# A change to a kernel

A Trainium2 kernel in raw Bass. Each change is traced through the code before it is run; then its result is given, and at the end why.

## The inputs

The reference program's inputs, by name, type and shape:

~~~text
x: float32 [2, 2048, 512]
cond_8: float32 [2, 8]
L0_cond_weight: float32 [8, 512, 512]
L0_cond_mask: float32 [512, 512]
L0_cond_bias: float32 [512]
L0_ffn_w_gate: float32 [2048, 512]
L0_ffn_w_up: float32 [2048, 512]
L0_ffn_w_down: float32 [512, 2048]
~~~

## The kernel

This version passes the check below. Parts that the changes do not touch are left out, as marked.

~~~python
from contextlib import ExitStack
import concourse.bass as bass
from concourse import mybir
F32 = mybir.dt.float32
BF16 = mybir.dt.bfloat16
F16 = mybir.dt.float16
ALU = mybir.AluOpType
ACT = mybir.ActivationFunctionType
AX = mybir.AxisListType
P = 128
BATCH, SEQ, HID, INNER, G = 2, 2048, 512, 2048, 8
TILES = BATCH * SEQ // P
HALF = TILES // BATCH
KH = HID // P
CH = INNER // 512
# ... lines 16 to 21 left out
XSLOTS = 8
LATE = TILES - 2
# ... lines 24 to 28 left out
PAIR_END = LATE // 2
COND_C = 6
SUM_BANK = (7, 7, 7)
ROUND = 12582912.0
QMAX = 127.0
FLOOR = 1e-5
GATE, UP, MIX = 4, 0, 6
GA, GB, LAST = (4, 6, 0), (5, 7, 3), (6, 7, UP)
DOWN, UDOWN = 2, 3
GFIRST = 3
GROUPS = HALF - GFIRST
GSTEP = 2 * GFIRST
USTEP = 10
UFIRST = (USTEP - GSTEP) // 2
# ... lines 43 to 45 left out
NB = HID // 2
def cond_bank(t):
    return t % 8 if t < PLAIN or t >= LATE else 2 * ((t // 2 - 7) % 3) + t % 2
def tiles_read(t):
    return t + 1 if t < PLAIN else PLAIN + t - LATE + 1
def apart(j):
    return isinstance(j, int) and (j < UDOWN or j == PAIRS - 1)
def down_places(j):
    if apart(j):
        return (DOWN, slice(0, HID // 2)), (DOWN + 1 if j < UDOWN else GB[0], slice(0, HID // 2))
    return (DOWN, slice(0, HID // 2)), (DOWN, slice(HID // 2, HID))
def pair_banks(r):
    return cond_bank(2 * r), cond_bank(2 * r + 1)
KB = KI // 2
QBUF = 4
LOOP = range(3, 7)
def build(nc, xT, x, y_col, wcond, mask, bias, w_gate, w_up, w_down, out):
    with ExitStack() as ctx:
        def sb(name, shape, dt):
            return ctx.enter_context(nc.sbuf_tensor(name, shape, dt))
        def sem(name):
            return ctx.enter_context(nc.semaphore(name))
        tern_gate = sb("tern_gate", [P, CH, KH, 512], F16)
        tern_up = sb("tern_up", [P, CH, KH, 512], F16)
        tern_down = sb("tern_down", [P, KI, HID], F16)
        mask_sb = tern_down[:, :, :].rearrange("p a n -> p (a n)").bitcast(F32).rearrange("p (b k n) -> p b k n", b=BATCH, k=KH)
        w_bot = sb("w_bot", [P, BATCH, KH, HID], F32)
        qT = sb("qT", [P, TILES, KH, P], F16)
        xT_sb = sb("xT_sb", [P, XSLOTS, KH, P], F32)
        wc = sb("wc", [P, KH, BLOCKS, HID], F32)
# ... lines 76 to 81 left out
        prod = area[:, 0:4096].rearrange("p (b n) -> p b n", b=2)
        qsum = area[:, 4096:6144].bitcast(F16).rearrange("p (i k n) -> p i k n", i=4, k=KB)
        q2 = area[:, 6144:7168].bitcast(F16)
# ... lines 85 to 95 left out
        ushared = post[:, 3584:4096]
# ... lines 97 to 101 left out
        bias_sb = sb("bias_sb", [P, HID], F32)
# ... lines 103 to 113 left out
        h_unit = sb("h_unit", [P, TILES], F32)
        gate_unit = sb("gate_unit", [P, TILES], F32)
        up_step = sb("up_step", [P, TILES], F32)
        out_unit = sb("out_unit", [P, TILES], F32)
        step_inv = sb("step_inv", [P, TILES], F32)
        p_floor = sb("p_floor", [P, TILES], F32)
# ... lines 120 to 122 left out
        p_scale = sb("p_scale", [P, 2], F32)
# ... lines 124 to 130 left out
        ps = ctx.enter_context(nc.psum_tensor("ps", [P, 8, 512], F32))
        s_small = sem("s_small")
        s_bias = sem("s_bias")
        s_mask = [[sem(f"s_mask{b}_{k}") for k in range(KH)] for b in range(BATCH)]
        s_wc = [[sem(f"s_wc{k}_{i}") for i in range(4)] for k in range(KH)]
# ... lines 136 to 138 left out
        s_q2T = [sem(f"s_q2T{i}") for i in range(2)]
# ... lines 140 to 180 left out
        prod_ready = sem("prod_ready")
        part_ready = sem("part_ready")
        p_col = sem("p_col")
# ... lines 184 to 186 left out
        even_rounded = sem("even_rounded")
# ... lines 188 to 190 left out
        up_half_psum = sem("up_half_psum")
# ... lines 192 to 197 left out
        gc22_done = [sem(f"gc22_done{q}") for q in range(3)]
        gsilu_ready = [sem(f"gsilu_ready{q}") for q in range(2)]
# ... lines 200 to 208 left out
        s_xtail = sem("s_xtail")
        s_last = sem("s_last")
        q2_ready = [sem(f"q2_ready{i}") for i in range(2)]
        down_psum = sem("down_psum")
        result_ready = sem("result_ready")
# ... lines 214 to 220 stand in the diff
                   tern_down[:, :].rearrange("p (a k) n -> p a (k n)", a=PIECES).bitcast(BF16)]
        terns = [tern_gate[:, :].rearrange("p c k n -> p c (k n)"), tern_up[:, :].rearrange("p c k n -> p c (k n)"),
                 tern_down[:, :].rearrange("p (a k) n -> p a (k n)", a=PIECES)]
        def pair_shared(r):
            return shared0[:, r % 2] if 2 * r < HALF else cond_shared_sb[:, r % 2]
        block = ctx.enter_context(nc.Block())
        @block.sync
        def _(sp):
# ... lines 229 to 254 left out
            sp.dma_start(bias_sb[:, :], bias.partition_broadcast(P)).then_inc(s_bias, 16)
# ... lines 256 to 258 left out
            for k in range(KH):
# ... lines 260 to 269 left out
            sp.wait_ge(mix_psum, 2 * KH)
# ... lines 271 to 300 left out
            def transpose_q2(t):
                if t >= QBUF:
                    sp.wait_ge(down_psum, 7 * ((t - QBUF) // 2 + 1))
                for half in range(2):
                    sp.wait_ge(q2_ready[half], t + 1)
                    sp.dma_start_transpose(q2T[:, t % QBUF, KB * half:KB * half + KB, :],
                                           q2[:, 1024 * half:1024 * half + 1024]).then_inc(s_q2T[half], 16)
            def store(t):
                par = t % 2
                sp.wait_ge(result_ready, t + 1)
                sp.dma_start(out[t], result[:, par]).then_inc(s_store[par], 16)
# ... lines 312 to 324 stand in the diff
                    for q in range(QSLOTS):
                        sp.wait_ge(s_qT[q], 16 * (TILES // QSLOTS))
                    for i in range(2):
                        sp.dma_start(x_tail[:, i], x[LATE + i]).then_inc(s_xtail, 16)
            transpose_q2(TILES - 1)
            store(LATE - 2)
            sp.wait_ge(last_ready, 1)
            sp.dma_start(out[LATE], h_sb[:, 0]).then_inc(s_last, 16)
            for half in range(2):
                cut = slice(NB * half, NB * half + NB)
                sp.wait_ge(last_ready, 2 + half)
                sp.dma_start(out[LATE + 1][:, cut], h_sb[:, 1, cut]).then_inc(s_last, 16)
# ... lines 337 to 340 left out
        def _(pool):
# ... lines 342 to 346 left out
            def combine_gate(q):
                combos, done = gcombo[q], gcombo_ready[q]
                pool.wait_ge(tern_done, PIECES)
                pool.wait_ge(cond_psum, LATE - 2 if q == 0 else LATE)
# ... lines 351 to 359 left out
            def combine_cond(b):
# ... lines 361 to 363 left out
                pool.wait_ge((w_bot0_ready, w_bot1_ready)[b], KH)
# ... lines 365 to 370 left out
            def apply_mask(k):
                pool.wait_ge(half_merged, 2 * k + 2)
                pool.wait_ge(s_mask[1][k], 16)
                nc.gpsimd.tensor_tensor(w_bot[:, 1, k], w_bot[:, 1, k], mask_sb[:, 1, k], ALU.mult).then_inc(w_bot1_ready, 1)
            def scale_piece(m, a):
                pool.wait_ge(mean_step, 3 * (m + 1))
                nc.gpsimd.tensor_scalar(raws[m][:, a], raws[m][:, a], w_inv[:, m:m + 1], ROUND, ALU.mult, ALU.add
                                        ).then_inc(scaled, 1)
            def pair_sum(r, i):
# ... lines 380 to 389 left out
                in0, in1, op = ((a21, a22, ALU.add), (sums[:, 0], a11, ALU.subtract), (a11, a21, ALU.subtract),
# ... lines 391 to 399 left out
            for k in range(KH):
# ... lines 401 to 425 left out
            def unit_of(t):
                pool.wait_ge(p_col, 3 * t + 1)
                nc.gpsimd.tensor_scalar(out_unit[:, t:t + 1], p_max[:, t % 2:t % 2 + 1], up_step[:, t:t + 1], w_mean[:, 2:3],
                                        ALU.mult, ALU.mult).then_inc(unit_done, 1)
            def finish_first(j):
# ... lines 431 to 433 left out
                nc.gpsimd.tensor_tensor(result[:, 0], result[:, 0], x_res[:, 0], ALU.add).then_inc(result_ready, 1)
            def scale_c22(j):
                pool.wait_ge(c22_done, j + 1)
                nc.gpsimd.tensor_scalar(result[:, 1, NB:HID], result[:, 1, NB:HID], out_unit[:, 2 * j + 1:2 * j + 2], 1.0,
                                        ALU.mult, ALU.mult).then_inc(c22_scaled, 1)
            def finish_second(j):
# ... lines 440 to 442 left out
                nc.gpsimd.tensor_tensor(result[:, 1], result[:, 1], x_res[:, 1], ALU.add).then_inc(result_ready, 1)
            def add_tiles(g, i):
                t0, t1, b = GSTEP + 2 * g, GSTEP + 2 * g + 1, g % 2
                a11, a12, a21, a22 = qT[:, t0, 0:2], qT[:, t0, 2:4], qT[:, t1, 0:2], qT[:, t1, 2:4]
                if i == 0:
                    if g == 0:
                        pool.wait_ge(cond_psum, TILES)
                        for q in range(QSLOTS):
                            pool.wait_ge(s_qT[q], 16 * ((LATE - 1 - q) // QSLOTS + 1))
                    if g == GROUPS - 1:
                        for q in range(QSLOTS):
                            pool.wait_ge(s_qT[q], 16 * (TILES // QSLOTS))
# ... lines 455 to 461 left out
                in0, in1, op = ((a21, a22, ALU.add), (gsum[:, b, 0], a11, ALU.subtract), (a11, a21, ALU.subtract),
                                (a12, gsum[:, b, 1], ALU.subtract))[i]
                nc.gpsimd.tensor_tensor(gsum[:, b, i], in0, in1, op).then_inc(gsum_ready, 1)
            def combine_up(k):
                b11, b12, b21, b22 = tern_up[:, 0, k], tern_up[:, 2, k], tern_up[:, 0, 2 + k], tern_up[:, 2, 2 + k]
                if k == 0:
                    pool.wait_ge(prod_ready, 4 * GSTEP)
# ... lines 469 to 476 left out
                b0 = 2 * j % QBUF
                pool.wait_ge(sum_ready, 2 * j + 2)
                pool.wait_ge(down_psum, 7 * j - 2)
                nc.gpsimd.tensor_tensor(qsum[:, 3], q2T[:, b0, KB:KI], qsum[:, 1], ALU.subtract).then_inc(sum3_ready, 1)
            def second_sum(j):
# ... lines 482 to 508 stand in the diff
                        add_tiles((t - GSTEP + 2) // 2, 0)
                        add_tiles((t - GSTEP + 2) // 2, 1)
                    if t >= 4:
                        finish_first((t - 4) // 2)
                else:
# ... lines 514 to 519 left out
                        finish_second((t - 5) // 2)
                if t in (GSTEP, GSTEP + 1):
                    combine_up(t - GSTEP)
                unit_of(t)
                if t == 1:
                    combine_gate(1)
# ... lines 526 to 534 stand in the diff
                finish_second((t - 5) // 2)
                unit_of(t)
                second_sum((t - 3) // 2)
                if t + 1 < TILES - 2:
                    add_tiles((t - GSTEP + 3) // 2, 0)
                    add_tiles((t - GSTEP + 3) // 2, 1)
# ... lines 541 to 549 stand in the diff
            scale_c22(PAIRS - 1)
            finish_second(PAIRS - 1)
        @block.scalar
        def _(act):
            def abs_sum_piece(m, a):
                act.wait_ge(s_raw[m][a], 16)
                if m == 2 and a == 0:
                    act.wait_ge(w_bot1_ready, KH)
# ... lines 558 to 560 left out
            def cond_convert(t):
# ... lines 562 to 564 left out
                nc.scalar.activation(q_sb[:, q], h_sb[:, slot], ACT.Copy, bias=-ROUND).then_inc(q_ready, 1)
            def cond_round(t):
                slot = t % HSLOTS
                act.wait_ge(h_col, 3 * t + 3)
                nc.scalar.activation(h_sb[:, slot], h_sb[:, slot], ACT.Copy, bias=ROUND, scale=h_inv[:, slot:slot + 1]
# ... lines 570 to 572 left out
            def seed_bias(r):
# ... lines 574 to 578 left out
                nc.scalar.activation(ps[:, pair_banks(r)[1], 0:NB], bias_sb[:, 0:NB], ACT.Copy).then_inc(cond_seeded, 1)
            def copy_first(r):
# ... lines 581 to 584 left out
                nc.scalar.activation(ps[:, b0, 0:NB], ps[:, b1, 0:NB], ACT.Copy).then_inc(cond_copied, 1)
            def scale_down(a):
                act.wait_ge(mean_step, 9)
                nc.scalar.activation(raws[2][:, a], raws[2][:, a], ACT.Copy, bias=ROUND, scale=w_inv[:, 2:3]).then_inc(scaled_down, 1)
            def pair_round(r, i):
# ... lines 590 to 592 left out
                nc.scalar.activation(h_sb[:, t % HSLOTS], ps[:, pair_banks(r)[i]], ACT.Copy, bias=ROUND, scale=h_inv[:, c:c + 1]
# ... lines 594 to 600 left out
            def silu_chunk(s, i):
# ... lines 602 to 605 left out
                if n >= 2:
                    act.wait_ge(prod_ready, n - 1)
                bank = (GATE, GATE + 1)[i % 2] if s < GSTEP - 1 else GB[i % 2]
                nc.scalar.activation(silu[:, n % 2], ps[:, bank], ACT.Silu, scale=unit_column(s)).then_inc(silu_ready, 1)
            def copy_gshared(g, q):
                act.wait_ge(group_psum[q], 7 * g + 1)
                if g > 0:
                    act.wait_ge(gc22_done[q], g)
                nc.scalar.activation(gshared[:, q], ps[:, GA[q]], ACT.Copy).then_inc(gshared_copied[q], 1)
            def copy_ushared(n):
                act.wait_ge(group_psum[2], 7 * n + 1)
                if n > 0:
                    act.wait_ge(gc22_done[2], n)
# ... lines 619 to 625 stand in the diff
                if g == 0:
                    act.wait_ge(silu_ready, 4 * GSTEP)
                nc.scalar.activation(ps[:, GB[q]], ps[:, GA[q]], ACT.Copy).then_inc(gseed_copied[q], 1)
            def silu_block(g, q, i):
                s = GSTEP + 2 * g
# ... lines 631 to 634 left out
                else:
                    act.wait_ge(gc22_done[q], g + 1)
                if g > 0 or i >= 2:
                    act.wait_ge(prod_ready, 4 * s + q + (-3, -1, 1, 3)[i])
                source = (ps[:, GB[q]], ps[:, GB[q]], ps[:, GA[q]], gc22[:, q])[i]
                nc.scalar.activation(gsilu[:, q, i % 2], source, ACT.Silu, scale=unit_column(s + i // 2)
                                     ).then_inc(gsilu_ready[q], 1)
            def round_tile(t, par):
# ... lines 643 to 652 stand in the diff
                else:
                    act.wait_ge(last_rounded, half + 1)
                if t > 0:
                    act.wait_ge(s_q2T[half], 16 * t)
                nc.scalar.activation(q2[:, 1024 * half:1024 * half + 1024], prod[:, par, 1024 * half:1024 * half + 1024],
                                     ACT.Copy, bias=-ROUND).then_inc(q2_ready[half], 1)
            def copy_shared(j):
# ... lines 660 to 662 left out
                bank, cut = down_places(j)[1]
                nc.scalar.activation(shared, ps[:, bank, cut], ACT.Copy).then_inc(shared_copied, 1)
            def copy_seed(j):
                act.wait_ge(down_psum, 7 * j + 2)
                act.wait_ge(shared_copied, j + 1)
                (abank, acut), (bank, cut) = down_places(j)
                nc.scalar.activation(ps[:, bank, cut], ps[:, abank, acut], ACT.Copy).then_inc(seed_copied, 1)
            def scale_c11(j):
# ... lines 671 to 674 left out
                bank, cut = down_places(j)[1]
                nc.scalar.activation(result[:, 0, 0:NB], ps[:, bank, cut], ACT.Copy, scale=out_unit[:, 2 * j:2 * j + 1]
                                     ).then_inc(c11_out, 1)
            def scale_c12(j):
# ... lines 679 to 682 left out
                bank, cut = down_places(j)[1]
                nc.scalar.activation(result[:, 0, NB:HID], ps[:, bank, cut], ACT.Copy, scale=out_unit[:, 2 * j:2 * j + 1]
                                     ).then_inc(c12_out, 1)
            def scale_c21(j):
# ... lines 687 to 690 left out
                nc.scalar.activation(result[:, 1, 0:NB], ps[:, DOWN, 0:NB], ACT.Copy, scale=out_unit[:, 2 * j + 1:2 * j + 2]
                                     ).then_inc(c21_out, 1)
            def odd_step(s):
                j = (s - 3) // 2 if s >= 3 else None
                g = (s - GSTEP) // 2 if s >= GSTEP else None
                nxt = (s + 1 - GSTEP) // 2 if GSTEP - 1 <= s < TILES - 1 else None
# ... lines 697 to 720 left out
                if s < GSTEP - 1:
                    convert(s - 1, 0, 0)
                    silu_chunk(s, 3)
                    convert(s - 1, 0, 1)
                    if j is not None:
                        copy_seed(j)
                else:
                    copy_seed(j)
                    convert(s - 1, 0, 0)
                if s == 1:
                    cond_round(LATE)
            def even_step(s):
# ... lines 733 to 744 left out
                if g is not None:
                    convert(s - 2, 0, 1)
# ... lines 747 to 754 left out
                if s > 0:
                    convert(s - 1, 1, 0)
                if j is not None:
                    scale_c12(j)
                if s > 0:
                    convert(s - 1, 1, 1)
                if g is None:
                    silu_chunk(s, 3)
                if s == 2:
                    cond_round(LATE + 1)
            def odd_half_step(s):
                j, g, nxt = (s - 3) // 2, (s - GSTEP) // 2, (s + 1 - GSTEP) // 2
                for i in (2, 3):
                    for q in range(2):
                        silu_block(g, q, i)
                scale_c21(j - 1)
# ... lines 771 to 776 stand in the diff
                copy_useed(nxt - UFIRST)
                copy_seed(j)
            def last_step():
                for i in (2, 3):
# ... lines 781 to 788 stand in the diff
                for q in range(2):
                    silu_block(g, q, 0)
                round_tile(s - 1, 1)
                scale_c11(j)
                for q in range(2):
                    silu_block(g, q, 1)
                convert(s - 1, 1, 0)
                convert(s - 1, 1, 1)
                scale_c12(j)
            for i in range(4):
                nc.scalar.dma_start(wc[:, 0, 2 * i:2 * i + 2], wcond[0, :, 2 * i:2 * i + 2]).then_inc(s_wc[0][i], 16)
            act.wait_ge(s_small, 16)
            nc.scalar.activation(warm[:, :], y_sb[:, 0:1], ACT.Silu)
            act.wait_ge(half_ready, 1)
            for k in range(KH):
                act.wait_ge(mix_psum, 2 * k + 1)
                for b in range(BATCH):
                    nc.scalar.activation(w_bot[:, b, k], ps[:, MIX], ACT.Copy, scale=half_on[:, b:b + 1]
# ... lines 807 to 845 left out
            for s in range(0, USTEP, 2):
                even_step(s)
                if s + 1 < USTEP - 1:
                    odd_step(s + 1)
            for s in range(USTEP - 1, TILES - 2, 2):
# ... lines 851 to 854 left out
            for half in range(2):
                convert(TILES - 1, 1, half)
            scale_c12(PAIRS - 1)
            scale_c21(PAIRS - 1)
            act.wait_ge(result_ready, LATE)
            nc.scalar.dma_start(out[LATE - 1], result[:, 1]).then_inc(s_store[1], 16)
        @block.vector
        def _(dve):
            def mix_weights():
                dve.wait_ge(ident_ready, 1)
                nc.vector.tensor_reduce(fold[:, :], ident[:, :].rearrange("p (g m) -> p m g", m=T16), AX.X, ALU.add
                                        ).then_inc(fold_ready, 1)
                nc.vector.tensor_reduce(half_on[:, :], ident[:, :].rearrange("p (c h m) -> p h c m", h=2, m=T16), AX.XY,
                                        ALU.add).then_inc(half_ready, 1)
                dve.wait_ge(s_small, 16)
                dve.wait_ge(fold_ready, 1)
                for i, b in enumerate((0, 1, 0)):
                    nc.vector.tensor_scalar(mix_w[:, T16 * i:T16 * i + T16], fold[:, :], y_sb[:, b:b + 1], None, ALU.mult
                                            ).then_inc(mix_w_ready, 1)
                dve.wait_ge(half_ready, 1)
            def merge_halves(k):
                for b in range(BATCH):
                    dve.wait_ge(mix_psum, 2 * k + 2)
                    dve.wait_ge(half_copied, 2 * k + b + 1)
                    nc.vector.scalar_tensor_tensor(out=w_bot[:, b, k], in0=ps[:, MIX + 1], scalar=half_on[:, 1 - b:2 - b],
                                                   in1=w_bot[:, b, k], op0=ALU.mult, op1=ALU.add).then_inc(half_merged, 1)
                    if b == 0:
                        apply_mask(k)
            def apply_mask(k):
                dve.wait_ge(half_merged, 2 * k + 1)
                dve.wait_ge(s_mask[0][k], 16)
                nc.vector.tensor_tensor(w_bot[:, 0, k], w_bot[:, 0, k], mask_sb[:, 0, k], ALU.mult).then_inc(w_bot0_ready, 1)
            def weight_mean(m):
                dve.wait_ge(abs_all_done, m + 1)
                nc.vector.tensor_reduce(w_mean[:, 3:4], ps[:, SUM_BANK[m], 0:PIECES], AX.X, ALU.add).then_inc(mean_step, 1)
                dve.wait_ge(mean_step, 3 * m + 1)
                nc.vector.tensor_scalar(w_mean[:, m:m + 1], w_mean[:, 3:4], 1.0 / (HID * INNER), FLOOR, ALU.mult, ALU.max
# ... lines 892 to 894 left out
            def ternary_piece(m, a):
# ... lines 896 to 900 left out
                nc.vector.tensor_scalar(terns[m][:, a], raws[m][:, a], -ROUND, 1.0, ALU.add, ALU.min).then_inc(clipped, 1)
                dve.wait_ge(clipped, n + 1)
                nc.vector.tensor_scalar(terns[m][:, a], terns[m][:, a], -1.0, None, ALU.max).then_inc(tern_done, 1)
            def cond_tile(t):
# ... lines 905 to 908 left out
                nc.vector.tensor_tensor(h_sb[:, slot], ps[:, cond_bank(t)], bias_sb[:, :], ALU.add).then_inc(h_ready, 1)
# ... lines 910 to 913 left out
                nc.vector.tensor_scalar(h_unit[:, t:t + 1], h_max[:, slot:slot + 1], FLOOR, 1.0 / QMAX, ALU.max, ALU.mult
# ... lines 915 to 917 left out
            def bias_difference():
                dve.wait_ge(s_bias, 16)
                nc.vector.tensor_tensor(bias_diff[:, :], bias_sb[:, NB:HID], bias_sb[:, 0:NB], ALU.subtract
                                        ).then_inc(bias_diff_ready, 1)
            def pair_share(r):
                dve.wait_ge(bias_diff_ready, 1)
                if r == PAIR0:
                    dve.wait_ge(w_bot1_ready, KH)
                dve.wait_ge(cond_shared, r - PAIR0 + 1)
                nc.vector.tensor_tensor(pair_shared(r), ps[:, COND_C, 0:NB], bias_diff[:, :], ALU.add
                                        ).then_inc(cond_shared_out, 1)
            def pair_seed(r):
# ... lines 930 to 932 left out
                nc.vector.tensor_tensor(ps[:, b0, NB:HID], ps[:, b1, 0:NB], pair_shared(r), ALU.add).then_inc(cond_summed, 1)
            def pair_c22(r):
# ... lines 935 to 937 left out
                nc.vector.tensor_tensor(ps[:, b1, NB:HID], ps[:, b1, 0:NB], pair_shared(r), ALU.add).then_inc(cond_c22, 1)
            def pair_largest(r):
# ... lines 940 to 946 left out
                for i in range(2):
                    nc.vector.tensor_scalar(h_unit[:, 2 * r + i:2 * r + i + 1], h_max[:, c + i:c + i + 1], FLOOR, 1.0 / QMAX,
                                            ALU.max, ALU.mult).then_inc(h_col, 1)
                dve.wait_ge(h_col, 6 * r + 4)
                nc.vector.reciprocal(h_inv[:, c:c + 2], h_unit[:, 2 * r:2 * r + 2]).then_inc(h_col, 2)
            def unit_step(half, i):
                cut = slice(HALF * half, HALF * half + HALF)
                if i == 0:
                    dve.wait_ge(mean_step, 6)
                    dve.wait_ge(h_col, 3 * HALF * (half + 1))
                    nc.vector.tensor_scalar(gate_unit[:, cut], h_unit[:, cut], w_mean[:, 0:1], None, ALU.mult
                                            ).then_inc(units_ready, 1)
                if i == 1:
                    nc.vector.tensor_scalar(up_step[:, cut], h_unit[:, cut], w_mean[:, 1:2], 1.0 / QMAX, ALU.mult, ALU.mult
                                            ).then_inc(units_ready, 1)
                if i == 2:
                    dve.wait_ge(units_ready, 4 * half + 2)
                    nc.vector.reciprocal(step_inv[:, cut], up_step[:, cut]).then_inc(units_ready, 1)
                if i == 3:
                    dve.wait_ge(units_ready, 4 * half + 3)
                    nc.vector.tensor_scalar(p_floor[:, cut], step_inv[:, cut], FLOOR / QMAX, None, ALU.mult
# ... lines 968 to 970 left out
            def add_blocks(j, i, b0, b1):
# ... lines 972 to 974 left out
                if i == 0:
                    for half in range(2):
                        dve.wait_ge(s_q2T[half], 32 * j + 32)
# ... lines 978 to 981 left out
                in0, in1, op = ((a21, a22, ALU.add), (qsum[:, 0], a11, ALU.subtract), (a11, a21, ALU.subtract),
# ... lines 983 to 985 left out
            def sum_seed(j):
# ... lines 987 to 989 left out
                bank, cut = down_places(j)[1]
                nc.vector.tensor_tensor(ps[:, bank, cut], ps[:, DOWN, 0:NB], shared, ALU.add).then_inc(seed_summed, 1)
            def sum_c22(j):
# ... lines 993 to 996 left out
                nc.vector.tensor_tensor(result[:, 1, NB:HID], ps[:, DOWN, 0:NB], shared, ALU.add).then_inc(c22_done, 1)
            def finish_last(i, c=None):
# ... lines 999 to 1002 left out
                dve.wait_ge(unit_done, TILES)
                nc.vector.scalar_tensor_tensor(out=h_sb[:, i, lo:hi], in0=ps[:, bank, 0:hi - lo], scalar=column(out_unit, LATE + i),
                                               in1=x_tail[:, i, lo:hi], op0=ALU.mult, op1=ALU.add).then_inc(last_ready, 1)
            def product(s, par, i, g=None, n=None):
# ... lines 1007 to 1009 left out
                else:
                    dve.wait_ge(gsilu_ready[i % 2], 4 * g + 2 * par + i // 2 + 1)
                    source = gsilu[:, i % 2, i // 2]
                up = ps[:, GB[2] if isinstance(s, int) and s == USTEP - 1 and i == 2 else UP + i % 2]
                if n is None:
                    dve.wait_ge(up_psum, 4 * s + i + 1)
                elif i % 2 == 1:
                    dve.wait_ge(up_half_psum, 2 * s + i // 2 + 1 - 2 * USTEP)
                    if isinstance(s, int) and s == TILES - 1 and i == 3:
# ... lines 1019 to 1025 stand in the diff
                if i % 2 == 0 and not (isinstance(s, int) and s < 2):
                    dve.wait_ge(q2_ready[i // 2], s - 1)
                nc.vector.tensor_tensor(prod[:, par, 512 * i:512 * i + 512], up, source, ALU.mult
                                        ).then_inc(prod_ready, 1)
            def sum_gseed(g, q):
                dve.wait_ge(group_psum[q], 7 * g + 4)
                dve.wait_ge(gshared_copied[q], g + 1)
                dve.wait_ge(gsilu_ready[q], 4 * g + 1)
                nc.vector.tensor_tensor(ps[:, GB[q]], ps[:, GA[q]], gshared[:, q], ALU.add).then_inc(gseed_summed[q], 1)
            def sum_gc22(g, q):
                first = isinstance(g, int) and g == 0
                dve.wait_ge(group_psum[q], 7 * g + 5)
                if not first:
                    dve.wait_ge(gsilu_ready[q], 4 * g)
                nc.vector.tensor_tensor(gc22[:, q], ps[:, GA[q]], gshared[:, q], ALU.add).then_inc(gc22_done[q], 1)
            def sum_useed(n):
                dve.wait_ge(group_psum[2], 7 * n + 4)
                dve.wait_ge(gshared_copied[2], n + 1)
                dve.wait_ge(prod_ready, 8 * n + 4 * USTEP + 1)
# ... lines 1045 to 1051 stand in the diff
                                        ).then_inc(part_ready, 2)
            def largest(s, par, i, lo, hi):
                dve.wait_ge(prod_ready, 4 * s + hi)
                nc.vector.tensor_reduce(p_part[:, par, i:i + 1], prod[:, par, 512 * lo:512 * hi], AX.X, ALU.max,
                                        apply_absolute_value=True).then_inc(part_ready, 1)
            def step(s, par, late=None, j=None, b0=0, g=None):
# ... lines 1058 to 1065 left out
                last = isinstance(s, int) and s == TILES - 1
# ... lines 1067 to 1072 left out
                if j is not None and par == 1:
                    add_blocks(j, 1, b0, b1)
                    if not (isinstance(s, int) and s == USTEP - 1):
# ... lines 1076 to 1093 left out
            def half_step(s, par, j, b0, g, n):
                last = isinstance(s, int) and s == TILES - 1
# ... lines 1096 to 1106 left out
                    product(s, par, 2, g, n)
                if par == 1:
                    add_blocks(j, 1, b0, b0 + 1)
                else:
                    sum_seed(j)
# ... lines 1112 to 1120 stand in the diff
                if par == 0:
                    sum_c22(j)
                    largest(s, par, 1, 2, 4)
                elif last:
                    largest(s, par, 1, 3, 4)
# ... lines 1126 to 1128 left out
            def find_scale(s, par, two=True):
# ... lines 1130 to 1132 left out
                nc.vector.tensor_scalar(p_max[:, par:par + 1], p_part[:, par, 0:1], p_part[:, par, 1:2] if two else column(p_floor, s),
                                        column(p_floor, s), ALU.max, ALU.max).then_inc(p_col, 1)
                dve.wait_ge(p_col, 3 * s + 1)
                nc.vector.reciprocal(p_inv[:, par:par + 1], p_max[:, par:par + 1]).then_inc(p_col, 1)
                dve.wait_ge(p_col, 3 * s + 2)
                nc.vector.tensor_scalar(p_scale[:, par:par + 1], p_inv[:, par:par + 1], QMAX, None, ALU.mult
                                        ).then_inc(p_col, 1)
            def round_last():
                dve.wait_ge(p_col, 3 * TILES)
                for half in range(2):
                    cut = prod[:, 1, 1024 * half:1024 * half + 1024]
                    nc.vector.tensor_scalar(cut, cut, p_scale[:, 1:2], ROUND, ALU.mult, ALU.add).then_inc(last_rounded, 1)
            mix_weights()
            for k in range(KH):
# ... lines 1147 to 1180 left out
            step(1, 1, LATE)
            step(2, 0, LATE + 1)
            step(3, 1, j=0, b0=0)
            for s in range(4, USTEP):
                step(s, s % 2, j=(s - 4 + s % 2) // 2, b0=(s - 4 + s % 2) % QBUF,
                     g=(s - GSTEP) // 2 if s >= GSTEP else None)
                if s < 8:
                    unit_step(1, s - 4)
                if s == 7:
# ... lines 1190 to 1196 stand in the diff
                half_step(4 * u + 3, 1, 2 * u, 0, 2 * u + 1 - GFIRST, 2 * u + 1 - USTEP // 2)
            for s in range(4 * LOOP[-1] + 4, TILES):
                half_step(s, s % 2, (s - 4 + s % 2) // 2, (s - 4 + s % 2) % QBUF, (s - GSTEP) // 2, (s - USTEP) // 2)
            round_last()
            add_blocks(PAIRS - 1, 3, (LATE - 2) % QBUF, (LATE - 1) % QBUF)
            sum_seed(PAIRS - 1)
            add_blocks(PAIRS - 1, 2, (LATE - 2) % QBUF, (LATE - 1) % QBUF)
# ... lines 1204 to 1208 left out
        def _(pe):
            def cond_products(t, ks):
                for k in ks:
                    ins = nc.tensor.matmul(ps[:, cond_bank(t)], xT_sb[:, t % XSLOTS, k], w_bot[:, t // HALF, k],
                                           start=(k == 0), stop=(k == KH - 1))
                    if k == KH - 1:
                        ins.then_inc(cond_psum, 1)
            def mix_products(k):
# ... lines 1217 to 1219 left out
                for half in range(2):
                    for c in range(4):
                        if half == 0:
                            pe.wait_ge(s_wc[k][c], 16)
                        ins = nc.tensor.matmul(ps[32 * c:32 * c + 32, MIX + half], mix_w[:, T16 * half:T16 * half + 32],
                                               wc[:, k, 2 * c + half], start=True, stop=True)
                    ins.then_inc(mix_psum, 1)
# ... lines 1227 to 1232 left out
            def tile_of(t, k):
                return qT[:, t, k] if isinstance(t, int) else qT[:, bass.ds(t, 1), k].rearrange("p a n -> p (a n)")
            def gate_chunk(s, i):
# ... lines 1236 to 1238 left out
                if s == GSTEP - 1:
                    bank = GB[i % 2]
                    if i == 0:
                        pe.wait_ge(silu_ready, 4 * s)
                    if i == 1:
                        pe.wait_ge(h_ready, tiles_read(TILES - 1))
                for k in range(KH):
                    ins = nc.tensor.matmul(ps[:, bank], tile_of(s, k), tern_gate[:, i, k], start=(k == 0), stop=(k == KH - 1))
                ins.then_inc(gate_psum, 1)
            def up_chunk(s, i):
                if not (isinstance(s, int) and s == 0 and i < 2):
                    pe.wait_ge(prod_ready, 4 * s + i - 1)
                bank = UP + i % 2
                if isinstance(s, int) and s == USTEP - 1 and i == 2:
                    bank = GB[2]
                    pe.wait_ge(c12_out, UDOWN)
                for k in range(KH):
                    ins = nc.tensor.matmul(ps[:, bank], tile_of(s, k), tern_up[:, i, k], start=(k == 0), stop=(k == KH - 1))
                ins.then_inc(up_psum, 1)
            def half_chunk(s, i):
                final = isinstance(s, int) and s == TILES - 1 and i == 3
                pe.wait_ge(prod_ready, 4 * s - 1 if final else 4 * s + i - 1)
                for k in range(KH):
                    ins = nc.tensor.matmul(ps[:, GB[2] if final else UP + 1], tile_of(s, k), tern_up[:, i, k], start=(k == 0), stop=(k == KH - 1))
                ins.then_inc(up_half_psum, 1)
            def chunk(s, i):
                gate_chunk(s, i)
                up_chunk(s, i)
            def group_product(g, q, i, t0, b):
                n = g if q < 2 else g - UFIRST
                first = isinstance(n, int) and n == 0
                if i == 0:
                    if q == 2:
                        if first:
                            pe.wait_ge(ucombo_ready, 8)
                        pe.wait_ge(prod_ready, 4 * t0 - 3)
                    elif first:
                        pe.wait_ge(gcombo_ready[q], 8)
                        pe.wait_ge(h_ready, tiles_read(TILES - 1))
                        pe.wait_ge(silu_ready, 4 * GSTEP - 4)
                    else:
                        pe.wait_ge(gsilu_ready[q], 4 * g - 1)
# ... lines 1281 to 1286 left out
                if i == 6:
                    pe.wait_ge(gc22_done[q], n + 1)
                if i in (0, 3, 4, 5):
                    pe.wait_ge(gsum_ready, 4 * g + (1, 0, 0, 2, 4, 3)[i])
                bank = (GA, GA, GB, GA, GA, GB, GA)[i][q]
                for k in range(2):
                    if i in (1, 2, 6):
                        tile = tile_of(t0 + (1 if i == 6 else 0), k + (0 if i == 1 else 2))
# ... lines 1295 to 1299 left out
                    else:
                        weight = (ucombo[0][:, k], tern_up[:, 0, k], tern_up[:, 0, 2 + k], ucombo[1][:, k], ucombo[2][:, k],
                                  tern_up[:, 2, 2 + k], ucombo[3][:, k])[i]
                    ins = nc.tensor.matmul(ps[:, bank], tile, weight, start=(i < 2 and k == 0), stop=(k == 1),
                                           skip_group_check=(i >= 2))
                ins.then_inc(group_psum[q], 1)
            def down_product(j, i, b0, b1):
# ... lines 1307 to 1313 left out
                if i == 0 and isinstance(j, int) and j == PAIRS - 1:
                    pe.wait_ge(gsilu_ready[0], 4 * GROUPS - 2)
# ... lines 1316 to 1325 left out
                if i in (1, 2):
                    pe.wait_ge(s_q2T[i - 1], 32 * j + 16)
                if i == 6:
                    pe.wait_ge(s_q2T[1], 32 * j + 32)
# ... lines 1330 to 1335 left out
                bank, cut = down_places(j)[(1, 0, 1, 0, 1, 0, 0)[i]]
                for k in range(KB):
# ... lines 1338 to 1341 left out
                    ins = nc.tensor.matmul(ps[:, bank, cut], tile, weight, start=(i < (2 if apart(j) else 1) and k == 0), stop=(k == KB - 1),
                                           skip_group_check=(i >= (2 if apart(j) else 1)))
                ins.then_inc(down_psum, 1)
            def down_plain(t, half):
                pe.wait_ge(s_q2T[half], 16 * t + 16)
                for k in range(KB * half, KB * half + KB):
                    ins = nc.tensor.matmul(ps[:, LAST[0]], q2T[:, t % QBUF, k], tern_down[:, k], start=(k == 0),
                                           stop=(k == KI - 1))
                if half == 1:
                    ins.then_inc(plain_psum, 1)
            def down_cut(t, half, c):
                pe.wait_ge(s_q2T[half], 16 * t + 16)
                if half == 0 and c == 0:
                    pe.wait_ge(prod_ready, 4 * TILES)
                for k in range(KB * half, KB * half + KB):
                    ins = nc.tensor.matmul(ps[:, LAST[1 + c], 0:NB], q2T[:, t % QBUF, k],
                                           tern_down[:, k, NB * c:NB * c + NB], start=(k == 0), stop=(k == KI - 1))
                if half == 1:
                    ins.then_inc(plain_psum, 1)
# ... lines 1361 to 1363 left out
            for k in range(1, KH):
# ... lines 1365 to 1367 left out
            early_products(KH - 1, range(FIRST, EARLY))
# ... lines 1369 to 1377 left out
            def pair_product(r, i):
# ... lines 1379 to 1404 left out
                for k in range(2):
# ... lines 1406 to 1409 left out
                    ins = nc.tensor.matmul(place, tile, weight, start=(i == 0 and k == 0), stop=(k == 1),
                                           skip_group_check=(i > 0))
                if i == 0:
                    ins.then_inc(cond_shared, 1)
                if i == 1:
                    ins.then_inc(cond_first, 1)
                if i == 3:
                    ins.then_inc(cond_u2, 1)
                if i == 4:
                    ins.then_inc(cond_u3, 1)
                if i == 6:
                    ins.then_inc(cond_psum, 2)
            for t in range(EARLY, SEEDED):
                pe.wait_ge(s_xT[t % XSLOTS], 16 * (t // XSLOTS + 1))
                if t == MIX:
                    pe.wait_ge(half_copied, 2 * KH)
                if t == MIX + 1:
                    pe.wait_ge(half_merged, 2 * KH)
                cond_products(t, range(KH))
            for r in range(PAIR0, PAIR_END):
                if r == HALF // 2:
                    pe.wait_ge(w_bot1_ready, KH)
# ... lines 1432 to 1446 left out
            for s in range(3):
                if s < 2:
                    pe.wait_ge(s_qT[s], 16)
                else:
                    for q in range(QSLOTS):
                        pe.wait_ge(s_qT[q], 16 * ((LATE - 1 - q) // QSLOTS + 1))
                if s == 0:
                    pe.wait_ge(tern_done, PIECES)
                    pe.wait_ge(h_rounded, LATE - 4)
# ... lines 1456 to 1460 left out
                    pe.wait_ge(h_rounded, LATE - 2)
                for c in range(CH):
# ... lines 1463 to 1467 left out
                    if (s, c) in LATE_SLICES:
                        i, k = LATE_SLICES[s, c]
                        t = LATE + i
# ... lines 1471 to 1475 left out
            pe.wait_ge(h_rounded, LATE)
            def step(s, odd, j, b0, g, gb):
                first = isinstance(j, int) and j == 0
                for i in range(CH):
# ... lines 1480 to 1491 left out
                    if odd:
# ... lines 1493 to 1496 left out
                        if i >= 1 and g is not None:
                            for q in range(3 if isinstance(s, int) and s == USTEP - 1 else 2):
# ... lines 1499 to 1534 left out
                    for q in range(3):
                        group_product(g + 1, q, 2, s + 1, 1 - gb)
            step(3, 1, 0, 0, None, 0)
            for s in range(4, USTEP):
                g = (s - GSTEP) // 2
                step(s, s % 2, (s - 4 + s % 2) // 2, (s - 4 + s % 2) % QBUF, g if s >= GSTEP - 1 else None, g % 2)
# ... lines 1541 to 1547 stand in the diff
                odd_half_step(4 * u + 3, 2 * u, 0, 2 * u + 1 - GFIRST, 1 - GFIRST % 2)
            for q in range(QSLOTS):
                pe.wait_ge(s_qT[q], 16 * (TILES // QSLOTS))
            for s in range(4 * LOOP[-1] + 4, TILES):
                g = (s - GSTEP) // 2
                (even_half_step, odd_half_step)[s % 2](s, (s - 4 + s % 2) // 2, (s - 4 + s % 2) % QBUF,
                                                       g if s < TILES - 1 else None, g % 2)
            b0 = (LATE - 2) % QBUF
            down_product(PAIRS - 1, 2, b0, b0 + 1)
            down_product(PAIRS - 1, 3, b0, b0 + 1)
            for half in range(2):
                down_plain(LATE, half)
            down_product(PAIRS - 1, 4, b0, b0 + 1)
            down_product(PAIRS - 1, 5, b0, b0 + 1)
            for c in range(2):
                down_cut(LATE + 1, 0, c)
            down_product(PAIRS - 1, 6, b0, b0 + 1)
            for c in range(2):
                down_cut(LATE + 1, 1, c)
def kernel(x, cond_8, L0_cond_weight, L0_cond_mask, L0_cond_bias, L0_ffn_w_gate, L0_ffn_w_up, L0_ffn_w_down):
# ... lines 1568 to 1573 left out
    tiles = x.reshape(TILES, P, HID)
    swap = np.arange(P) ^ T16
    xT = tiles.reshape(TILES, P, KH, P).transpose(0, 3, 2, 1)
    xT = np.concatenate([xT[:HALF], xT[HALF:][:, swap]])
    mask = np.asarray(L0_cond_mask).reshape(HID, KH, P).transpose(2, 1, 0)
    arrays = {
# ... lines 1580 to 1582 left out
        "wcond": a(np.asarray(L0_cond_weight).reshape(G, HID, KH, BLOCKS, T16).transpose(2, 0, 4, 3, 1).reshape(KH, P, BLOCKS, HID)),
        "mask": a(np.stack([mask, mask[swap]])),
        "bias": a(np.asarray(L0_cond_bias)),
        "w_gate": a(np.asarray(L0_ffn_w_gate).reshape(CH, 512, KH, P).transpose(0, 3, 2, 1).reshape(PIECES, P, 2048)),
        "w_up": a(np.asarray(L0_ffn_w_up).reshape(CH, 512, KH, P).transpose(0, 3, 2, 1).reshape(PIECES, P, 2048)),
# ... lines 1588 to 1591 left out
    out = nc.dram_tensor("out", (TILES, P, HID), F32, kind="ExternalOutput").ap()
# ... lines 1593 to 1595 left out
~~~

## The check

Each version is built for the chip and then run in the instruction-level simulator with its race detector on. The run must end, and the outputs must be finite and agree with the reference within bounds. A version can fail by a data race, a semaphore race, a deadlock, NaN or inf, wrong values, a read of memory that it has not written, or a refusal by the build. The simulator fills memory that was never written with NaN and refuses most reads of bytes that still belong to an earlier tile.

## Change 1, to the kernel above

~~~diff
--- before.py
+++ after.py
@@ -214,7 +214,6 @@
         plain_psum = sem("plain_psum")
         last_ready = sem("last_ready")
         last_rounded = sem("last_rounded")
-        tail_rounded = sem("tail_rounded")
         raws = [raw_a, raw_b, raw_a]
         abs_out = [tern_gate[:, :].rearrange("p c k n -> p c (k n)").bitcast(BF16),
                    tern_up[:, :].rearrange("p c k n -> p c (k n)").bitcast(BF16),
@@ -312,13 +311,13 @@
                 if t + 2 < LATE:
                     sp.dma_start(x_res[:, par], x[t + 2]).then_inc(s_xres[par], 16)
             for s in range(1, TILES):
+                if s % 2 == 0 or s < 5 or s >= USTEP - 1:
+                    transpose_q2(s - 1)
                 if s % 2 == 1 and s >= 5:
                     store(s - 5)
-                    if s == TILES - 1:
+                    store(s - 4)
+                    if s < USTEP - 1:
                         transpose_q2(s - 1)
-                    store(s - 4)
-                if s < TILES - 1:
-                    transpose_q2(s - 1)
                 if s in (2, 3):
                     transpose_q(LATE + s - 2)
                 if s == 4:
@@ -482,27 +481,14 @@
                 b0 = 2 * j % QBUF
                 pool.wait_ge(down_psum, 7 * j - 1)
                 nc.gpsimd.tensor_tensor(qsum[:, 2], q2T[:, b0, 0:KB], q2T[:, b0 + 1, 0:KB], ALU.subtract).then_inc(sum2_ready, 1)
-            def round_even(t):
+            def round_even(t, half):
                 pool.wait_ge(p_col, 3 * t + 3)
-                nc.gpsimd.tensor_scalar(prod[:, 0], prod[:, 0], p_scale[:, 0:1], ROUND, ALU.mult, ALU.add).then_inc(even_rounded, 1)
+                cut = prod[:, 0, 1024 * half:1024 * half + 1024]
+                nc.gpsimd.tensor_scalar(cut, cut, p_scale[:, 0:1], ROUND, ALU.mult, ALU.add).then_inc(even_rounded, 1)
             def convert_even(t):
-                pool.wait_ge(even_rounded, (t - USTEP) // 2 + 2)
-                for half in range(2):
-                    cut = slice(1024 * half, 1024 * half + 1024)
-                    pool.wait_ge(s_q2T[half], 16 * t)
-                    nc.gpsimd.tensor_scalar(q2[:, cut], prod[:, 0, cut], -ROUND, 1.0, ALU.add, ALU.mult).then_inc(q2_ready[half], 1)
-            def round_first_half(t):
-                pool.wait_ge(p_col, 3 * t + 3)
-                cut = prod[:, 0, 0:1024]
-                nc.gpsimd.tensor_scalar(cut, cut, p_scale[:, 0:1], ROUND, ALU.mult, ALU.add).then_inc(even_rounded, 1)
-            def convert_half(t, half):
-                if half == 0:
-                    pool.wait_ge(even_rounded, (t - USTEP) // 2 + 2)
-                else:
-                    pool.wait_ge(tail_rounded, 1)
-                pool.wait_ge(s_q2T[half], 16 * t)
-                cut = slice(1024 * half, 1024 * half + 1024)
-                nc.gpsimd.tensor_scalar(q2[:, cut], prod[:, 0, cut], -ROUND, 1.0, ALU.add, ALU.mult).then_inc(q2_ready[half], 1)
+                pool.wait_ge(even_rounded, t - USTEP + 4)
+                pool.wait_ge(s_q2T[1], 16 * t)
+                nc.gpsimd.tensor_scalar(q2[:, 1024:2048], prod[:, 0, 1024:2048], -ROUND, 1.0, ALU.add, ALU.mult).then_inc(q2_ready[1], 1)
             for t in range(USTEP - 1):
                 if t % 2 == 0:
                     if GSTEP - 2 <= t:
@@ -526,9 +512,10 @@
                 if t == 2:
                     combine_gate(0)
             for t in range(USTEP - 1, TILES - 1, 2):
-                round_even(t - 1)
+                round_even(t - 1, 0)
+                round_even(t - 1, 1)
+                convert_even(t - 1)
                 scale_c22((t - 5) // 2)
-                convert_even(t - 1)
                 add_tiles((t - GSTEP + 1) // 2, 3)
                 add_tiles((t - GSTEP + 1) // 2, 2)
                 third_sum((t - 3) // 2)
@@ -541,9 +528,9 @@
                 finish_first((t - 3) // 2)
                 unit_of(t + 1)
             scale_c22(PAIRS - 2)
-            round_first_half(LATE)
-            for half in range(2):
-                convert_half(LATE, half)
+            round_even(LATE, 0)
+            round_even(LATE, 1)
+            convert_even(LATE)
             finish_second(PAIRS - 2)
             unit_of(TILES - 1)
             finish_first(PAIRS - 1)
@@ -619,7 +606,7 @@
                 nc.scalar.activation(ushared, ps[:, GA[2]], ACT.Copy).then_inc(gshared_copied[2], 1)
             def copy_useed(n):
                 act.wait_ge(group_psum[2], 7 * n + 2)
-                act.wait_ge(prod_ready, 4 * (USTEP - 1) + 3 if n == 0 else 4 * (USTEP + 2 * n - 2) + 3)
+                act.wait_ge(prod_ready, 4 * (USTEP + 2 * n - 1) + 3)
                 nc.scalar.activation(ps[:, GB[2]], ps[:, GA[2]], ACT.Copy).then_inc(gseed_copied[2], 1)
             def copy_gseed(g, q):
                 act.wait_ge(group_psum[q], 7 * g + 2)
@@ -643,10 +630,10 @@
                 act.wait_ge(p_col, 3 * t + 3)
                 nc.scalar.activation(prod[:, par], prod[:, par], ACT.Copy, bias=ROUND, scale=p_scale[:, par:par + 1]
                                      ).then_inc(p_rounded, 1)
-            def round_half(t, half):
-                act.wait_ge(p_col, 3 * t + 3)
-                cut = prod[:, t % 2, 1024 * half:1024 * half + 1024]
-                nc.scalar.activation(cut, cut, ACT.Copy, bias=ROUND, scale=p_scale[:, t % 2:t % 2 + 1]).then_inc(tail_rounded, 1)
+            def convert_even(t):
+                act.wait_ge(even_rounded, t - USTEP + 3)
+                act.wait_ge(s_q2T[0], 16 * t)
+                nc.scalar.activation(q2[:, 0:1024], prod[:, 0, 0:1024], ACT.Copy, bias=-ROUND).then_inc(q2_ready[0], 1)
             def convert(t, par, half):
                 if t < TILES - 1:
                     act.wait_ge(p_rounded, t + 1 if t < USTEP - 2 else USTEP - 2 + (t - USTEP + 3) // 2)
@@ -771,6 +758,7 @@
                 for q in range(2):
                     copy_gshared(nxt, q)
                 copy_ushared(nxt - UFIRST)
+                convert_even(s - 1)
                 copy_shared(j)
                 for q in range(2):
                     copy_gseed(nxt, q)
@@ -781,8 +769,8 @@
                     for q in range(2):
                         silu_block(GROUPS - 1, q, i)
                 scale_c21(PAIRS - 2)
-                round_half(LATE, 1)
                 copy_shared(PAIRS - 1)
+                convert_even(LATE)
                 copy_seed(PAIRS - 1)
             def even_half_step(s):
                 j, g = (s - 4) // 2, (s - GSTEP) // 2
@@ -1019,7 +1007,7 @@
                         up = ps[:, GB[2]]
                 elif i == 2 and par == 1:
                     dve.wait_ge(gc22_done[2], n + 1)
-                    up = bias_sb[:, :]
+                    up = ps[:, GB[2]]
                 else:
                     dve.wait_ge(group_psum[2], 7 * n + (3, 7, 6)[i + par])
                     up = ps[:, (GB, GA)[par][2]]
@@ -1045,7 +1033,8 @@
                 nc.vector.tensor_tensor(ps[:, GB[2]], ps[:, GA[2]], ushared, ALU.add).then_inc(gseed_summed[2], 1)
             def sum_uc22(n):
                 dve.wait_ge(group_psum[2], 7 * n + 5)
-                nc.vector.tensor_tensor(bias_sb[:, :], ps[:, GA[2]], ushared, ALU.add).then_inc(gc22_done[2], 1)
+                dve.wait_ge(prod_ready, 8 * n + 4 * USTEP + 3)
+                nc.vector.tensor_tensor(ps[:, GB[2]], ps[:, GA[2]], ushared, ALU.add).then_inc(gc22_done[2], 1)
             def largest_of_all(s, par):
                 dve.wait_ge(prod_ready, 4 * s + 4)
                 nc.vector.tensor_reduce(p_part[:, par, 0:1], prod[:, par], AX.X, ALU.max, apply_absolute_value=True
@@ -1112,9 +1101,10 @@
                     for q in range(2):
                         sum_gc22(g, q)
                     largest(s, par, 0, 0, 2)
-                    sum_uc22(n)
                 if not last:
                     product(s, par, 2, g, n)
+                if par == 0:
+                    sum_uc22(n)
                 if last:
                     largest(s, par, 0, 0, 3)
                 product(s, par, 3, g, n)
@@ -1190,7 +1180,7 @@
                     dve.wait_ge(units_ready, 8)
             for s in range(USTEP, 4 * LOOP[0]):
                 half_step(s, s % 2, (s - 4 + s % 2) // 2, (s - 4 + s % 2) % QBUF, (s - GSTEP) // 2, (s - USTEP) // 2)
-            with dve.Fori(LOOP[0], LOOP[-1] + 1, 1) as u:
+            for u in LOOP:
                 half_step(4 * u, 0, 2 * u - 2, 0, 2 * u - GFIRST, 2 * u - USTEP // 2)
                 half_step(4 * u + 1, 1, 2 * u - 1, 2, 2 * u - GFIRST, 2 * u - USTEP // 2)
                 half_step(4 * u + 2, 0, 2 * u - 1, 2, 2 * u + 1 - GFIRST, 2 * u + 1 - USTEP // 2)
@@ -1541,7 +1531,7 @@
             for s in range(USTEP, 4 * LOOP[0]):
                 g = (s - GSTEP) // 2
                 (even_half_step, odd_half_step)[s % 2](s, (s - 4 + s % 2) // 2, (s - 4 + s % 2) % QBUF, g, g % 2)
-            with pe.Fori(LOOP[0], LOOP[-1] + 1, 1) as u:
+            for u in LOOP:
                 even_half_step(4 * u, 2 * u - 2, 0, 2 * u - GFIRST, GFIRST % 2)
                 odd_half_step(4 * u + 1, 2 * u - 1, 2, 2 * u - GFIRST, GFIRST % 2)
                 even_half_step(4 * u + 2, 2 * u - 1, 2, 2 * u + 1 - GFIRST, 1 - GFIRST % 2)
~~~

### Trace

1. Hunks in order.
 - `tail_rounded` declaration removed.
 - SP loop: the order of `transpose_q2(s - 1)` against `store` changes.
 - Pool: `round_even(t, half)` rounds halves of `prod[:, 0]`, two `even_rounded` increments per tile. `convert_even` keeps only half 1 of `q2`. `round_first_half` and `convert_half` go.
 - Pool loop and tail: `convert_even` moves before `scale_c22`.
 - Act `copy_useed`: new `prod_ready` count. `round_half` becomes Act's `convert_even` (half 0), called in `odd_half_step` and `last_step`.
 - DVE `product`: odd tile, i=2 reads `ps[:, GB[2]]` (bank 3) instead of `bias_sb`. `sum_uc22` writes bank 3, waits on `prod_ready`, and moves after product 2.
 - DVE and PE `Fori` become Python loops over `LOOP`.

2. Constants: TILES 32, LATE 30, USTEP 10, GSTEP 6, UFIRST 2, GROUPS 13; PAIRS is 15, since the PAIRS-1 tail uses slot `(LATE - 2) % QBUF`. GA=(4,6,0), GB=(5,7,3).

3. SP order. s=1..4 give T0..T3. s=5: stores 0,1, T4. s=6: T5. s=7: stores 2,3, T6. s=8: T7. s=9: T8, stores 4,5. s=11: T10, stores 6,7. s=31: T30, stores 26,27, then T31 and store 28; Act stores 29. Every tile occurs once. Can T10 wait on something behind stores 6,7? Pool reaches `round_even(10, 0)` after `finish_first(3)`, tile 6, whose `x_res` load sits in store(4) at s=9. Act reaches `convert_even(10)` after `scale_c21(3)`, tile 7, which reuses the slot of store(5), also at s=9. T10 needs `down_psum` 28, pair j=3. No printed wait closes a cycle. At the end T30 needs `down_psum` 98 (j=13); Act's `scale_c11(14)` would reuse the slot of store(26), which stands before T31.

4. `even_rounded` counts. Tile 8 gives 1 and 2; Act waits 8-10+3=1, Pool waits 8-10+4=2. Tile 10: 3 and 4 against 3 and 4. Tile 28: 21 and 22. Tile 30: 23 and 24 against 23 and 24. Act calls: `odd_half_step` for s=9..29 serves tiles 8..28, `last_step` tile 30. The body of the Act loop is left out, but it starts at USTEP-1.

5. `q2` and `prod`. Each half conversion waits `s_q2T[half]` at 16*t, so T(t-1) has read `q2`. The later overwrite of `prod` by `product(s, 0, i)` waits `q2_ready[i // 2] >= s - 1`, covering tile s-2 in that half, for i=0 and i=2. Half 0 comes from Act and half 1 from Pool, each with its own semaphore. Closed.

6. Could Act's `convert_even(s - 1)` block before `copy_shared(j)`? It needs `p_col` of tile s-1. At the tail the removed `round_half(LATE, 1)` waited the same quantity before `copy_shared(PAIRS - 1)`. In the middle, tile s-1's products need silu blocks 0 and 1 from the even step and group results of the same group, none of which needs Act's copies later in step s. Some DVE lines are left out; no printed line makes a cycle.

7. Bank 3 in a middle group, n=1 (tiles 12, 13). `product(12,0,0)` reads bank 3 at `group_psum[2]` 10, giving `prod_ready` 49. `sum_useed(1)` waits 8+40+1=49, then writes it. PE i=5 accumulates, count 13, and `product(12,0,2)` reads it and gives 51. `sum_uc22(1)` waits 8+40+3=51, writes bank 3, and `gc22_done[2]` becomes 2. `product(13,1,2)` waits 2 and reads it, giving 55. Next writer: `copy_useed(2)` waits 4*(10+4-1)+3=55. Correct. For n=0 the count is 39, `product(9,·,2)`, the earlier use of GB[2].

8. Does moving `sum_uc22` behind product 2 deadlock with PE? Product 2 needs count 7n+6, from i=5; only i=6 waits `gc22_done[q] >= n + 1`. i=5 precedes i=6 in the counting, so the chain advances. The PSUM page says VectorE writes neither set nor clear the written-bits, so the bits on bank 3 stay as before.

9. The last group, n=10 (tiles 30, 31). `product(30,0,2)` gives `prod_ready` 4*30+3=123. `sum_uc22(10)` waits 80+40+3=123 and writes bank 3; `product(30,0,3)` gives 124. `product(31,1,2)` now reads bank 3 and gives 127. Who else writes bank 3 here? `half_chunk(31, 3)`: `final` is true, the target is `ps[:, GB[2] if final ...]`, with `start=(k == 0)`. Its wait is `prod_ready, 4 * s - 1 if final`, which is 4*31-1=123.

10. Does another PE wait hold this matmul until 127? `half_chunk(31, 1)` waits 4*31+0=124, which puts the write after `sum_uc22(10)` but not after `product(31,1,2)`. `down_product(14, 0)` waits `gsilu_ready[0]` 4*13-2=50, Act's block 1 of the last group, which precedes blocks 2 and 3; product(31,·,2) needs `gsilu_ready[0]` 4*12+2+1+1=52. A wait on qsum[0] from `add_blocks(14, 0)` would not do it either: DVE issues that sum before product(31,·,2). The product in DVE's last step stands before `add_blocks(j, 1)`, whose sum, by the same scheme as `gsum_ready` counts, feeds i=3, and `down_product(PAIRS - 1, 3)` is issued after the loop. Parts of the PE step are left out, so its placement is unseen; the printed waits stop at 124.

11. Would a DVE-side wait order it the other way? `product(31,1,3)` waits `up_half_psum` 2*31+1+1-20=44, read after write only. Product 2 waits `gc22_done[2]`, `gsilu_ready` and `q2_ready[1] >= 30`, none tied to `half_chunk(31, 3)`. So the DVE read of uc22 in bank 3 and the PE write to bank 3 are unordered. Before the change, uc22 lived in `bias_sb`, so bank 3 was free exactly at 123, which is what 4*s-1 encodes. The PSUM page says a TensorE write beside a VectorE read in one bank and quadrant is a collision, and colliding reads return wrong data.

12. Unrolled loops: `LOOP` is 3..6, so s runs 12..27 with integers. The `isinstance` tests compare with 9, 31, 0, or j<3 and j=14. With j from 4 to 13 and n≥1 none fires wrongly. `tile_of` with an integer takes the direct slice. Closed.

13. Weighing: hand-off counts for the split rounding and for the middle groups hold. The remaining fault is at tile 31: `half_chunk(31, 3)` may overwrite bank 3 from `prod_ready` 123/124 on, while `product(31,1,2)` still needs uc22 there until 127. Wrong values could follow from the same spot, but the unordered access is met first. The forecast is a data race on PSUM bank 3; the remaining doubt is an unseen PE wait.

Verdict before the run: it fails with a data race (chance of passing: 13 in 100).

### Result

The version failed with a data race.

~~~text
PsumBankConflict: PSUM bank conflict (core 0): DVE READ(ps) and the earlier PE WRITE(ps) both use PSUM bank 3, partitions 0-31, and nothing orders them: the earlier instruction is PE instruction #1963 and engine DVE is only synchronized with PE instructions through #1951.
Prior Instruction I-6954 :  PE Matmult out=[dt.float32@ps_set+1536:[[4096, 128], [1, 512]]] in=[dt.float16@tern_up_set+7680:[[8192, 128], [1, 512]], dt.float16@qT_set+16256:[[16384, 128], [1, 128]]] start_tensor_calc=False stop_tensor_calc=True tile_size=(128, 128) tile_position=(0, 0)  update:S[up_half_psum]++1
Current Instruction I-4092 : DVE TensorTensor wait:S[q2_ready1]>=30 out=[dt.float32@wc_set+11264:[[16384, 128], [1, 512]]] in=[dt.float32@ps_set+1536:[[4096, 128], [1, 512]], dt.float32@xT_sb_set+2560:[[4096, 128], [1, 512]]] op=AluOpType.mult  update:S[prod_ready]++1
~~~

## Trying a fix

Steps 9 to 11 found it. PE #1963, which updates `up_half_psum`, is `half_chunk(31, 3)`, released at 123. The DVE read of `ps_set+1536`, waiting `q2_ready1` >= 30, is `product(31, 1, 2)`. The repair makes that chunk wait for 127, that product's own increment.

~~~diff
--- before.py
+++ after.py
@@ -1248,5 +1248,5 @@
             def half_chunk(s, i):
                 final = isinstance(s, int) and s == TILES - 1 and i == 3
-                pe.wait_ge(prod_ready, 4 * s - 1 if final else 4 * s + i - 1)
+                pe.wait_ge(prod_ready, 4 * s + 3 if final else 4 * s + i - 1)
                 for k in range(KH):
                     ins = nc.tensor.matmul(ps[:, GB[2] if final else UP + 1], tile_of(s, k), tern_up[:, i, k], start=(k == 0), stop=(k == KH - 1))
~~~

At 127 the read of uc22 in bank 3 has finished before `half_chunk(31, 3)` writes there, and `product(31, 1, 3)` still follows that chunk through `up_half_psum` 44. The new risk is a deadlock: product 2 must need nothing PE issues after this chunk. Its printed waits point to `half_chunk(31, 1)`, the last group and tile 29; left-out lines and a hidden fault in the tail remain the doubt. Chance of passing: 84 in 100.

The patched version passed the check.

The run confirms that the count of 127 closes the conflict and that no deadlock follows; it was not run on a chip. The patch cures the fault. The final chunk can no longer run beside product 2 of tile 31: in `UP + 1` the ordinary count would be 4·31+3−1 = 126, so the separate bank no longer allows an earlier start. The forecast named its doubt about left-out lines, and the run met no such dependence.

## Why change 1 failed

The code's missing order decides the case: a bank may be overwritten only after the last read of the value in it. Before change 1 uc22 lay in `bias_sb`, so `product(30, 0, 2)`, counted by 123, was bank 3's last reader before the final chunk, and the old wait covered it.

A chip would be exposed too (not run): the matmul can overwrite uc22 before it is read. If they overlap, the PSUM page says a TensorE write beside a VectorE read of one bank and quadrant raises `PSUM_COLLISION`, with mostly wrong reads.

The trace in hindsight. The forecast of the trace was right, and steps 9 to 11 decided it.

Step 1 is false in "Pool loop and tail": in the tail `scale_c22(PAIRS - 2)` still comes first, as it did before; `convert_even` moves before `scale_c22` in the loop alone.

Step 5 is false in "Half 0 comes from Act and half 1 from Pool": that holds for even tiles from 8 on; odd tiles take both halves from Act's `convert`. The `s_q2T` wait at 16·t still orders both.

Step 12 is false in "With j from 4 to 13": at u=6 the last j is 2·6 = 12. Its list of the tests also leaves out `s < 2` in `product`. Its finding stands.

Steps 4, 6 and 10 rested partly on left-out lines. The failing run settles step 10's doubt: no unseen PE wait holds the matmul until 127, since the message has the PE write as the earlier access. The patched version's pass agrees with what steps 4 and 6 found.

To carry over. When a value moves from SBUF into a PSUM bank, list every later writer of that bank, the peeled last iteration included, and check that each one is ordered after the value's new last read, by its own wait or by an earlier one that it follows, or, where one engine both reads and writes, by an explicit drain.
